# A change to a kernel

A Trainium2 kernel in raw Bass. Each change is traced through the code before it is run; then its result is given, and at the end why.

## The inputs

From the reference program:

~~~python
kernel_name = 'mk_adaln_d1_jaxref_r8_9651f8'
~~~

The reference program's inputs, by name, type and shape:

~~~text
L0_attn_x: float32 [16, 256, 128]
L0_attn_Wq: float32 [128, 128]
L0_attn_bq: float32 [128]
L0_attn_Wk: float32 [128, 128]
L0_attn_bk: float32 [128]
L0_attn_Wv: float32 [128, 128]
L0_attn_bv: float32 [128]
L0_attn_Wo: float32 [128, 128]
L0_attn_bo: float32 [128]
L0_attn_W1: float32 [128, 512]
L0_attn_b1: float32 [512]
L0_attn_W2: float32 [512, 128]
L0_attn_b2: float32 [128]
L0_attn_g1: float32 [128]
L0_attn_beta1: float32 [128]
L0_attn_g2: float32 [128]
L0_attn_beta2: float32 [128]
L0_ffn_W_r: float32 [128, 128]
L0_ffn_W_k: float32 [128, 128]
L0_ffn_W_v: float32 [128, 128]
L0_ffn_mu_r: float32 [128]
L0_ffn_mu_k: float32 [128]
L0_c: float32 [16, 128]
L0_wmod: float32 [128, 768]
~~~

## The kernel

This version passes the check below. Parts that the changes do not touch are left out, as marked.

~~~python
from contextlib import ExitStack
import numpy as np
import concourse.bass as bass
from concourse import mybir
F32 = mybir.dt.float32
BF16 = mybir.dt.bfloat16
ALU = mybir.AluOpType
ACT = mybir.ActivationFunctionType
S, L, D = 16, 256, 128
NC = L // 128
H, DH = 16, 8
# ... lines 12 to 20 stand in the diff
        def sb(name, shape, dt=F32):
            return ctx.enter_context(nc.sbuf_tensor(name, shape, dt))
        def sem(name):
            return ctx.enter_context(nc.semaphore(name))
        banks = [ctx.enter_context(nc.psum_tensor(f"bank{i}", [128, 512], F32)) for i in range(8)]
        kqvo = sb("kqvo", [128, 4, D])
        wk, wq, wv, wo = (kqvo[:, i, :] for i in range(4))
        w12 = sb("w12", [128, 2, FF * 128])
# ... lines 29 to 42 stand in the diff
        silu2 = sb("silu2", [128, S])
        siluT = sb("siluT", [128, S])
        modT = sb("modT", [128, KINDS, S])
        row_in = sb("row_in", [S, 3, D])
        gate_sign = sb("gate_sign", [S, 2, D])
        gate_pos = sb("gate_pos", [S, 2, D])
        gate_size = sb("gate_size", [S, 2, D])
# ... lines 50 to 60 stand in the diff
        n1 = [sb(f"n1_{p}", [128, NC, D]) for p in range(2)]
# ... lines 62 to 68 stand in the diff
        ksum = a_sb[:, D:D + 1]
        kv_raw = sb("kv_raw", [128, D])
        kvs = sb("kvs", [128, D + H])
        den = sb("den", [128, NC, H])
        rden = sb("rden", [128, NC, H])
        att = sb("att", [128, NC, D])
        attT = sb("attT", [128, L])
        ny = sb("ny", [128, NC, D])
        x1T = sb("x1T", [128, L])
        hid = sb("hid", [128, FF, L])
# ... lines 79 to 82 left out
        keepT = sb("keepT", [128, 2, L])
        mixT = sb("mixT", [128, 2, L])
        tanh_r = sb("tanh_r", [128, NC, D])
        relu_k = sb("relu_k", [128, L])
        ksqT = sb("ksqT", [128, L])
        wv_gate = sb("wv_gate", [128, D])
        prod = sb("prod", [128, NC, D])
        out_sb = sb("out_sb", [128, NC, D])
        NORMS = ("n1", "ny", "z", "n3")
        stats = {n: sb(f"stats_{n}", [128, NC, 6]) for n in NORMS}
        mv = {n: sb(f"mv_{n}", [128, NC, 2]) for n in NORMS}
# ... lines 94 to 100 stand in the diff
        gm_in = [sem(f"gm_in{p}") for p in range(2)]
# ... lines 102 to 108 stand in the diff
         kk_mm, kv_mm) = map(sem, ("hT_mm u_mm x1T_mm v_mm k_mm q_mm attT_mm w1a_mm w1b_mm h2T_mm y_mm aks_mm "
                                   "z_mm r_mm kk_mm kv_mm").split())
        (hT_ok, x1T_ok, expk_ok, expq_ok, attT_ok, hida_ok, hidb_ok, keep_ok, a_ok, tanh_ok, reluk_ok, ksq_ok) = map(
            sem, ("hT_ok x1T_ok expk_ok expq_ok attT_ok hida_ok hidb_ok keep_ok a_ok tanh_ok reluk_ok "
                 "ksq_ok").split())
        (n1_ok, ny_ok, n3_ok, k_ok, q_ok, wvm_ok, kvr_ok, den_ok, rden_ok, att_ok, z1_ok, x2_ok, mix_ok,
         prod_ok) = map(sem, ("n1_ok ny_ok n3_ok k_ok q_ok wvm_ok kvr_ok den_ok rden_ok att_ok z1_ok x2_ok mix_ok "
# ... lines 116 to 122 stand in the diff
        out_dram = out.rearrange("s (c p) d -> s p c d", p=128)
        def chunked(bank):
            return bank[:, 0:NC * D].rearrange("p (c d) -> p c d", c=NC)
        def steps(eng, step):
            for t in range(STEPS_DEEP + 1):
                step(0, t)
            with eng.Fori(STEPS_DEEP // 2, S // 2 - 1) as j:
                for off in (1, 2):
                    step(j, off)
            for t in range(S - 1, S + STEPS_DEEP):
                step(0, t)
        def live(j, off):
            return not isinstance(j, int) or 0 <= off < S
        def draining(j, off):
            return isinstance(j, int) and off >= S
        def hidden_bank(j, off):
            return banks[3] if draining(j, off) else banks[6]
        def need(eng, signal, count, most=S):
            if isinstance(count, int):
                count = min(count, most)
                if count <= 0:
                    return
            eng.wait_ge(signal, count)
        block = ctx.enter_context(nc.Block())
# ... lines 147 to 155 stand in the diff
            sp.dma_start(scratch["bv"], bv_rows[:, :]).then_inc(bv_stored, 16)
            sp.wait_ge(bv_stored, 16)
            def load_bv(j, off):
                if not live(j, off):
                    return
                s, p = 2 * j + off, off % 2
                need(sp, kvr_ok, s - 1)
                sp.dma_start(bv_row[p][:, :], scratch["bv"][bass.ds(s, 1), :].broadcast_to([128, D])).then_inc(bv_in[p], 16)
            def load_gm(j, off):
# ... lines 165 to 167 left out
                need(sp, wvg_ok, s - 1)
                sp.dma_start(gm_rows[p][:, :, :],
                             scratch["rows"][bass.ds(s, 1), :, :].broadcast_to([128, 3, D])).then_inc(gm_in[p], 16)
            def store(j, off):
# ... lines 172 to 174 left out
                need(sp, out_ok, s + 1)
                sp.dma_start(out_dram[bass.ds(s, 1), :, :, :].squeeze(0), out_sb[:, :, :]).then_inc(stored, 16)
            load_bv(0, 0)
            load_bv(0, 1)
            sp.wait_ge(gate_ok, 4)
            sp.dma_start(scratch["rows"], mod_rows[:, :, :]).then_inc(rows_stored, 16)
            sp.wait_ge(rows_stored, 16)
            def step(j, off):
                if not isinstance(j, int) or off > 0:
                    load_bv(j, off + 1)
                load_gm(j, off - 2)
                store(j, off - 4)
            steps(sp, step)
            sp.wait_ge(stored, 16 * S)
# ... lines 189 to 204 stand in the diff
            def step(j, off):
                t = 2 * j + off
                sa, sb_, sd, sc = t, t - 1, t - 2, t - 4
                if live(j, off):
# ... lines 209 to 219 stand in the diff
                    if isinstance(j, int) and sc == 0:
                        act.wait_ge(shift_cols, 2)
                    nc.scalar.activation(keepT[:, :, 0:1], modT[:, FIRST:FIRST + 2, bass.ds(sc, 1)], ACT.Copy)
                    for i in range(2):
                        last = nc.scalar.activation(keepT[:, i, 1:L], banks[2][:, 0:L - 1], ACT.Identity,
                                                    scale=mod_col(KEEP + i, sc), bias=mod_col(SB, sc))
                    last.then_inc(keep_ok, 1)
# ... lines 227 to 241 stand in the diff
                    nc.scalar.activation(attT[:, :], banks[0][:, 0:L], ACT.Copy).then_inc(attT_ok, 1)
                if live(j, off - 2):
# ... lines 244 to 250 stand in the diff
                    nc.scalar.activation(a_sb[:, :], banks[3][:, 0:D + 1], ACT.Copy).then_inc(a_ok, 1)
                if live(j, off - 4):
                    need(act, kk_mm, sc + 1)
                    nc.scalar.activation(relu_k[:, :], banks[2][:, 0:L], ACT.Relu).then_inc(reluk_ok, 1)
                    need(act, reluk_ok, sc + 1)
                    nc.scalar.activation(ksqT[:, :], relu_k[:, :], ACT.Square).then_inc(ksq_ok, 1)
                    need(act, prod_ok, sc)
                    need(act, r_mm, sc + 1)
                    nc.scalar.activation(tanh_r[:, :, :], chunked(banks[4]), ACT.Tanh, scale=0.5).then_inc(tanh_ok, 1)
            steps(act, step)
        @block.gpsimd
        def _(pool):
            nc.gpsimd.memset(ident[:, :], 0.0).then_inc(const_pool, 1)
            nc.gpsimd.memset(headmask[:, :, :], 1.0).then_inc(const_pool, 1)
            pool.wait_ge(const_pool, 2)
            nc.gpsimd.affine_select(out=ident[:, :], in_=ident[:, :], compare_op=ALU.not_equal, fill=1.0, base=0,
# ... lines 267 to 272 left out
            pool.dma_start(row_in[:, :, :], a["rows"].rearrange("(a k) d -> a k d", a=1).broadcast_to([S, 3, D])).then_inc(row_loaded, 16)
            pool.wait_ge(const_dve, 5)
            def norm_scale(name, count):
                need(pool, mv_ok[name], count)
                nc.gpsimd.tensor_tensor(vare[name][:, :], mv[name][:, :, 1], eps[:, :], ALU.add).then_inc(vare_ok[name], 1)
                need(pool, vare_ok[name], count)
                nc.gpsimd.tensor_tensor(rstd[name][:, :], vare[name][:, :], power[:, :], ALU.pow).then_inc(rstd_ok[name], 1)
            norm_scale("n1", 1)
            def step(j, off):
                t = 2 * j + off
                sa, sb_, sd, sp_, sc = t, t - 1, t - 2, t - 3, t - 4
                if live(j, off + 1):
                    norm_scale("n1", sa + 2)
                if live(j, off - 4):
                    need(pool, v_mm, sc)
                    if isinstance(j, int) and sc == 0:
# ... lines 289 to 294 stand in the diff
                    need(pool, a_ok, sa + 1)
                    nc.gpsimd.tensor_tensor(kvs[:, D:D + H], headmask[:, :, 0], ksum.broadcast_to([128, H]),
                                            ALU.mult).then_inc(s16_ok, 1)
                if live(j, off - 1):
                    norm_scale("ny", sb_ + 1)
                if live(j, off):
                    need(pool, kvr_ok, sa + 1)
                    nc.gpsimd.tensor_tensor(kvs[:, 0:D], kv_raw[:, :], headmask[:, :, :].rearrange("p h d -> p (h d)"),
                                            ALU.mult).then_inc(kv_ok, 1)
                if live(j, off - 2):
                    need(pool, x2_ok, sd)
                    need(pool, gm_in[off % 2], 16 * (j + (off - 2) // 2 + 1), 16 * S)
                    nc.gpsimd.tensor_tensor(xb[:, :, :], x_all[:, bass.ds(NC * sd, NC), :],
                                            gm_rows[off % 2][:, GB_ROW:GB_ROW + 1, :].broadcast_to([128, NC, D]),
                                            ALU.add).then_inc(xb_ok, 1)
                    norm_scale("z", sd + 1)
                if live(j, off - 4):
                    need(pool, stored, 16 * sc, 16 * S)
                    need(pool, prod_ok, sc + 1)
                    nc.gpsimd.tensor_tensor(out_sb[:, :, :], x2[off % 2][:, :, :], prod[:, :, :],
                                            ALU.add).then_inc(out_ok, 1)
            steps(pool, step)
        @block.vector
        def _(dve):
            nc.vector.memset(ones[:, :], 1.0).then_inc(const_dve, 1)
            nc.vector.memset(neg1[:, :], -1.0).then_inc(const_dve, 1)
            nc.vector.memset(ones3[:, :], 1.0).then_inc(const_dve, 1)
            nc.vector.memset(eps[:, :], EPS_LN).then_inc(const_dve, 1)
            nc.vector.memset(power[:, :], -0.5).then_inc(const_dve, 1)
            def norm_stats(name, source):
                for c in range(NC):
                    ins = nc.vector.bn_stats(stats[name][:, c, :], source(c))
# ... lines 327 to 332 left out
                    ins = nc.vector.bn_aggr(mv[name][:, c, :], stats[name][:, c, :])
                ins.then_inc(mv_ok[name], 1)
            def normalise(name, dest, source, count, signal):
                need(dve, rstd_ok[name], count)
                for c in range(NC):
                    last = nc.vector.tensor_scalar(dest[:, c, :], source(c), mv[name][:, c, 0:1], rstd[name][:, c:c + 1],
                                                   ALU.subtract, ALU.mult)
# ... lines 340 to 346 stand in the diff
                nc.vector.scalar_tensor_tensor(gate_size[:, :, :], raw, -1.0, gate_pos[:, :, :], ALU.mult,
                                               ALU.max).then_inc(gate_ok, 1)
                dve.wait_ge(gate_ok, 2)
                nc.vector.scalar_tensor_tensor(gates[:, :, :], gate_sign[:, :, :], -1.0, gate_size[:, :, :], ALU.add,
                                               ALU.mult).then_inc(gate_ok, 1)
                dve.wait_ge(gate_ok, 3)
                nc.vector.tensor_tensor(mod_rows[:, G_ROW, :], gates[:, 0, :], row_in[:, 0, :], ALU.mult)
                nc.vector.tensor_tensor(mod_rows[:, GB_ROW, :], gates[:, 0, :], row_in[:, 1, :], ALU.mult)
                nc.vector.tensor_scalar(mod_rows[:, GATE_ROW, :], gates[:, 1, :], 0.5, None, ALU.mult).then_inc(gate_ok, 1)
            def x_chunk(j, off):
                return lambda c: x_all[:, bass.ds(NC * (2 * j + off) + c, 1), :].squeeze(1)
            dve.wait_ge(x_in[0], 16)
            norm_stats("n1", x_chunk(0, 0))
            norm_mv("n1", 1)
            dve.wait_ge(tanh_c_ok, 1)
            nc.vector.scalar_tensor_tensor(silu2[:, :], tanh_c[:, :], 1.0, cols[:, 0:S], ALU.add, ALU.mult).then_inc(silu_ok, 1)
            dve.wait_ge(silu_ok, 1)
            nc.vector.tensor_scalar(siluT[:, :], silu2[:, :], 0.5, None, ALU.mult).then_inc(silu_ok, 1)
# ... lines 365 to 396 stand in the diff
                dve.wait_ge(shift_cols, 1)
                nc.vector.tensor_tensor(modT[:, KEEP:KEEP + 2, :], modT[:, CB:CB + 1, :].broadcast_to([128, 2, S]),
                                        modT[:, MOVE:MOVE + 2, :], ALU.subtract).then_inc(shift_cols, 1)
            def step_end(j, off):
                t = 2 * j + off
                sd, sc = t - 2, t - 4
                z = chunked(banks[6])
                if live(j, off - 2):
                    need(dve, z_mm, sd + 1)
                    norm_stats("z", lambda c: z[:, c, :])
                if live(j, off - 4):
                    need(dve, tanh_ok, sc + 1)
                    need(dve, v_mm, sc + 1)
                    nc.vector.scalar_tensor_tensor(prod[:, :, :], tanh_r[:, :, :], 1.0, chunked(banks[5]), ALU.add,
                                                   ALU.mult).then_inc(prod_ok, 1)
                if live(j, off - 2):
                    norm_mv("z", sd + 1)
            def step(j, off):
                t = 2 * j + off
                sa, sb_, sd, sp_, sc = t, t - 1, t - 2, t - 3, t - 4
                u = banks[1][:, 0:NC * (D + H)].rearrange("p (c e) -> p c e", c=NC)
                y = chunked(banks[1])
                z = chunked(banks[6])
                x2_p = x2[(off - 3) % 2]
# ... lines 421 to 428 stand in the diff
                        last = nc.vector.scalar_tensor_tensor(mixT[:, i, :], banks[2][:, 0:L], modT[:, MOVE + i, bass.ds(sc, 1)],
                                                              keepT[:, i, :], ALU.mult, ALU.add)
                    last.then_inc(mix_ok, 1)
                def next_n1():
                    need(dve, aks_mm, sa)
                    normalise("n1", n1[(off + 1) % 2], x_chunk(j, off + 1), sa + 2, n1_ok)
                if live(j, off + 1):
                    if isinstance(j, int) and t in (0, 3):
                        dve.wait_ge(x_in[1 if t == 0 else 2], 16)
                    norm_stats("n1", x_chunk(j, off + 1))
                    need(dve, stats_ok["n1"], sa + 2)
                if live(j, off - 1):
                    need(dve, u_mm, sb_ + 1)
                    nc.vector.tensor_scalar(den[:, :, :], u[:, :, D:D + H], EPS_ATTN, None, ALU.add).then_inc(den_ok, 1)
                if live(j, off + 1):
                    norm_mv("n1")
                if live(j, off - 1):
                    need(dve, den_ok, sb_ + 1)
# ... lines 447 to 449 left out
                if live(j, off - 3):
                    need(dve, rstd_ok["z"], sp_ + 1)
                    for c in range(NC):
                        last = nc.vector.scalar_tensor_tensor(z1[:, c, :], z[:, c, :], mv["z"][:, c, 0:1],
                                                              gm_rows[(off - 3) % 2][:, G_ROW, :], ALU.subtract, ALU.mult)
                    last.then_inc(z1_ok, 1)
                if live(j, off - 1):
                    need(dve, rden_ok, sb_ + 1)
                    for c in range(NC):
                        last = nc.vector.tensor_tensor(att[:, c, :].rearrange("p (h d) -> p h d", h=H),
                                                       u[:, c, 0:D].rearrange("p (h d) -> p h d", h=H),
                                                       rden[:, c, :].unsqueeze(2).broadcast_to([128, H, DH]), ALU.mult)
                    last.then_inc(att_ok, 1)
                if live(j, off):
                    need(dve, expk_ok, sa + 1)
                    nc.vector.scalar_tensor_tensor(k_sb[:, :, :], exp_k[:, :, :], 1.0, chunked(banks[4]), ALU.min,
                                                   ALU.max).then_inc(k_ok, 1)
                if live(j, off - 3):
                    need(dve, xb_ok, sp_ + 1)
                    need(dve, out_ok, sp_ - 1)
                    need(dve, z1_ok, sp_ + 1)
                    for c in range(NC):
                        last = nc.vector.scalar_tensor_tensor(x2_p[:, c, :], z1[:, c, :], rstd["z"][:, c:c + 1],
                                                              xb[:, c, :], ALU.mult, ALU.add)
# ... lines 474 to 480 left out
                if isinstance(j, int) and t < 3:
# ... lines 482 to 484 left out
                if live(j, off - 1):
                    need(dve, y_mm, sb_ + 1)
                    norm_stats("ny", lambda c: y[:, c, :])
                if live(j, off) and not (isinstance(j, int) and t < 3):
                    q_elu()
                if live(j, off - 1):
                    norm_mv("ny", sb_ + 1)
                if live(j, off - 3):
                    need(dve, h2T_mm, sp_)
                    normalise("n3", n3, lambda c: x2_p[:, c, :], sp_ + 1, n3_ok)
                if live(j, off):
                    need(dve, a_ok, sa + 1)
                    need(dve, bv_in[off % 2], 16 * (j + off // 2 + 1), 16 * S)
                    need(dve, kv_mm, sa + 1)
                    nc.vector.scalar_tensor_tensor(kv_raw[:, :], bv_row[off % 2][:, :], ksum, banks[3][:, 0:D],
                                                   ALU.mult, ALU.add).then_inc(kvr_ok, 1)
# ... lines 501 to 507 stand in the diff
        @block.tensor
# ... lines 509 to 525 stand in the diff
                nc.tensor.matmul(banks[3][0:S, 0:D], modT[:, SA, :], wv, start=True, stop=True).then_inc(bv_mm, 1)
            def transpose_in(bank, tile, signal):
# ... lines 528 to 539 stand in the diff
                        last = nc.tensor.matmul(banks[6][:, c * D:(c + 1) * D], hid[:, f, c * 128:(c + 1) * 128], w2[:, f, :],
                                                start=False, stop=(f == FF - 1 and c == NC - 1))
                return last
            def mix_products(j, off):
                sc = 2 * j + off - 4
                if live(j, off - 4):
                    if isinstance(j, int) and sc == 0:
                        pe.wait_ge(mix_loaded, 16)
                    need(pe, mix_ok, sc + 1)
                    nc.tensor.matmul(banks[2][:, 0:L], wkT, mixT[:, 1, :], start=True, stop=True).then_inc(kk_mm, 1)
                    need(pe, k_ok, sc + 5)
                    for c in range(NC):
                        last = nc.tensor.matmul(banks[4][:, c * D:(c + 1) * D], mixT[:, 0, c * 128:(c + 1) * 128], wrT,
                                                start=True, stop=True)
                    last.then_inc(r_mm, 1)
            def step(j, off):
                t = 2 * j + off
                sa, sb_, sd, sc = t, t - 1, t - 2, t - 4
                if live(j, off):
                    need(pe, n1_ok, sa + 1)
                    need(pe, attT_ok, sa - 1)
# ... lines 561 to 567 stand in the diff
                    need(pe, hida_ok, sd)
                    transpose_in(banks[7], ny, x1T_mm)
                if live(j, off - 4):
                    need(pe, n3_ok, sc + 1)
                    need(pe, reluk_ok, sc)
                    transpose_in(banks[2], n3, h2T_mm)
                if live(j, off - 1):
                    need(pe, s16_ok, sb_ + 1)
                    need(pe, kv_ok, sb_ + 1)
                    need(pe, q_ok, sb_ + 1)
                    need(pe, ny_ok, sb_)
                    for c in range(NC):
                        last = nc.tensor.matmul(banks[1][:, c * (D + H):(c + 1) * (D + H)], qT[:, c * 128:(c + 1) * 128],
                                                kvs[:, :], start=True, stop=True)
                    last.then_inc(u_mm, 1)
                if live(j, off):
# ... lines 584 to 601 stand in the diff
                                                start=True, stop=True)
                    last.then_inc(w1a_mm, 1)
                    if draining(j, off):
                        need(pe, kvr_ok, S)
                        need(pe, hidb_ok, sd)
                    else:
                        need(pe, z1_ok, sd)
                    for f in range(2):
                        last = nc.tensor.matmul(hidden_bank(j, off)[:, f * L:(f + 1) * L], w1[:, (2 + f) * 128:(3 + f) * 128],
                                                x1T[:, :], start=True, stop=True)
                    last.then_inc(w1b_mm, 1)
                if draining(j, off):
                    mix_products(j, off)
                if live(j, off - 1):
                    need(pe, att_ok, sb_ + 1)
                    need(pe, hT_ok, sb_ + 2)
                    transpose_in(banks[0], att, attT_mm)
                if live(j, off):
                    need(pe, k_ok, sa + 1)
                    need(pe, kvr_ok, sa)
# ... lines 622 to 648 stand in the diff
                    need(pe, a_ok, sa + 1)
                    need(pe, wvm_ok, sa + 1)
                    nc.tensor.matmul(banks[3][:, 0:D], a_sb[:, 0:D], wv_mod[:, :], start=True, stop=True).then_inc(kv_mm, 1)
                if live(j, off - 2):
                    feed_forward_out(0, 2)
                if live(j, off - 4):
                    need(pe, ksq_ok, sc + 1)
                    need(pe, wvg_ok, sc + 1)
                    need(pe, q_ok, sc + 5)
# ... lines 658 to 661 left out
                if live(j, off - 2):
                    feed_forward_out(2, FF).then_inc(z_mm, 1)
            steps(pe, step)
def kernel(**inputs):
    import concourse.bacc as bacc
    from concourse.bass_utils import run_bass_kernel_spmd
    nc = bacc.Bacc("TRN2", target_bir_lowering=False, num_devices=1)
    attn = {n: inputs[f"L0_attn_{n}"] for n in ("x", "Wq", "bq", "Wk", "bk", "Wv", "bv", "Wo", "bo", "W1", "b1", "W2", "b2",
                                               "g1", "beta1", "g2", "beta2")}
    ffn = {n: inputs[f"L0_ffn_{n}"] for n in ("W_r", "W_k", "W_v", "mu_r", "mu_k")}
    laid_out = {
# ... lines 673 to 684 stand in the diff
    for name, arr in laid_out.items():
        arr = np.ascontiguousarray(arr)
        arrays[f"in_{name}"] = arr
        aps[name] = nc.dram_tensor(f"in_{name}", arr.shape, mybir.dt.from_np(arr.dtype), kind="ExternalInput").ap()
    out = nc.dram_tensor("out", (S, L, D), F32, kind="ExternalOutput").ap()
    scratch = {"bv": nc.dram_tensor("bv_rows_dram", (S, D), F32, kind="Internal").ap(),
               "rows": nc.dram_tensor("mod_rows_dram", (S, 3, D), F32, kind="Internal").ap()}
# ... lines 692 to 694 left out
~~~

## The check

Each version is built for the chip and then run in the instruction-level simulator with its race detector on. The run must end, and the outputs must be finite and agree with the reference within bounds. A version can fail by a data race, a semaphore race, a deadlock, NaN or inf, wrong values, a read of memory that it has not written, or a refusal by the build. The simulator fills memory that was never written with NaN and refuses most reads of bytes that still belong to an earlier tile. The race detector takes semaphore waits and drains, with what follows from them, as order. Queue order serves between TensorE's matmuls and transposes, except in the row-tile case below; on another engine it does not order a compute instruction's write after an earlier compute instruction's read, whatever the distance. It also counts as data races, when nothing orders them, two engines on one PSUM bank and 32-partition quadrant, reads included; two matmuls from different row tiles of one tiling mode into one bank and quadrant; and two Pool instructions in which different Q7 cores both read or both write the same 16 partitions, the cores being counted from each operand's start partition. A wait on an engine's compute instruction covers its earlier compute instructions. Most reads of SBUF or PSUM bytes last written under another tensor's name are refused, padding included.

## Change 1, to the kernel above

~~~diff
--- before.py
+++ after.py
@@ -12,9 +12,10 @@
 FF = 4
 EPS_ATTN = 1e-6
 EPS_LN = 1e-5
-WARM = 7
+WARM = 6
 STEPS_DEEP = 4
-CA, CB, SA, SB, MOVE, KEEP, FIRST, KINDS = 0, 1, 2, 3, 4, 6, 8, 10
+G1, BETA1, MU, B1, BQ, B2, BO, COLS = (S + i for i in (0, 1, 2, 4, 8, 9, 10, 13))
+CA, CB, SA, SB, MOVE, KEEP, FIRST, SABO, KINDS = 0, 1, 2, 3, 4, 6, 8, 10, 11
 G_ROW, GB_ROW, GATE_ROW = range(3)
 def build(nc, a, out, scratch):
     with ExitStack() as ctx:
@@ -29,14 +30,17 @@
         w1, w2 = w12[:, 0, :], w12[:, 1, :].rearrange("p (f d) -> p f d", f=FF)
         mix_w = sb("mix_w", [128, 3, D])
         wrT, wkT, wvT = (mix_w[:, i, :] for i in range(3))
-        cols = sb("cols", [128, S + 8])
+        cols = sb("cols", [128, COLS])
         wmod = sb("wmod", [128, 6 * D])
         ident = sb("ident", [128, 128])
         ones = sb("ones", [128, 1])
         headmask = sb("headmask", [128, H, DH])
         power = sb("power", [128, NC])
         eps = sb("eps", [128, NC])
-        ones3 = sb("ones3", [3, L], BF16)
+        ones3 = sb("ones3", [3, 128], BF16)
+        bq_col = sb("bq_col", [128, 1])
+        b1_cols = sb("b1_cols", [128, FF])
+        beta1_b2 = sb("beta1_b2", [128, 1])
         neg1 = sb("neg1", [128, 1])
         table_load = sb("table_load", [128, 1])
         tanh_c = sb("tanh_c", [128, S])
@@ -50,11 +54,12 @@
         gates = sb("gates", [S, 2, D])
         mod_rows = sb("mod_rows", [S, 3, D])
         bv_rows = sb("bv_rows", [S, D])
-        bias3 = sb("bias3", [3, 4, D])
+        bias3 = sb("bias3", [3, D])
+        bias_k = sb("bias_k", [3, D])
         part_mask = sb("part_mask", [3, 2])
-        high = [sb(f"high{i}", [3, 4, D], BF16) for i in range(2)]
-        rest = sb("rest", [3, 4, D])
-        bias_parts = sb("bias_parts", [3, 4, D], BF16)
+        high = [sb(f"high{i}", [3, D], BF16) for i in range(2)]
+        rest = sb("rest", [3, D])
+        bias_parts = sb("bias_parts", [3, D], BF16)
         x_all = sb("x_all", [128, S * NC, D])
         bv_row = [sb(f"bv_row{p}", [128, D]) for p in range(2)]
         gm_rows = [sb(f"gm_rows{p}", [128, 3, D]) for p in range(2)]
@@ -62,7 +67,9 @@
         hT = [sb(f"hT{p}", [128, L]) for p in range(2)]
         exp_k = sb("exp_k", [128, NC, D])
         k_sb = sb("k_sb", [128, NC, D])
+        k_pair = sb("k_pair", [128, D])
         exp_q = sb("exp_q", [128, L])
+        relu_q = sb("relu_q", [128, L])
         qT = sb("qT", [128, L])
         a_sb = sb("a_sb", [128, D + 1])
         wv_mod = sb("wv_mod", [128, D])
@@ -94,7 +101,8 @@
         vare = {n: sb(f"vare_{n}", [128, NC]) for n in NORMS}
         rstd = {n: sb(f"rstd_{n}", [128, NC]) for n in NORMS}
         x_in = [sem(f"x_in{i}") for i in range(3)]
-        cols_loaded, wmod_loaded, kq_loaded = map(sem, ("cols_loaded", "wmod_loaded", "kq_loaded"))
+        cols_loaded, kq_loaded = sem("cols_loaded"), sem("kq_loaded")
+        wmod_loaded = [sem(f"wmod_loaded{i}") for i in range(2)]
         wvo_loaded, w12_loaded, mix_loaded = map(sem, ("wvo_loaded", "w12_loaded", "mix_loaded"))
         row_loaded, bias_loaded, bv_stored, rows_stored = map(sem, ("row_loaded", "bias_loaded", "bv_stored", "rows_stored"))
         bv_in = [sem(f"bv_in{p}") for p in range(2)]
@@ -102,7 +110,8 @@
         stored = sem("stored")
         const_pool, const_dve = sem("const_pool"), sem("const_dve")
         tanh_c_ok, silu_ok = sem("tanh_c_ok"), sem("silu_ok")
-        cols_mm, gates_mm, bv_mm = sem("cols_mm"), sem("gates_mm"), sem("bv_mm")
+        cols_mm, gates_mm, bv_mm, bias_mm, b1_mm = map(sem, ("cols_mm", "gates_mm", "bv_mm", "bias_mm", "b1_mm"))
+        bq_ok, b1_ok = sem("bq_ok"), sem("b1_ok")
         parts, cols_ok, bv_ok = sem("parts"), sem("cols_ok"), sem("bv_ok")
         gate_ok, shift_cols = sem("gate_ok"), sem("shift_cols")
         (hT_mm, u_mm, x1T_mm, v_mm, k_mm, q_mm, attT_mm, w1a_mm, w1b_mm, h2T_mm, y_mm, aks_mm, z_mm, r_mm,
@@ -116,7 +125,7 @@
                               "prod_ok").split())
         stats_ok = {n: sem(f"stats_ok_{n}") for n in NORMS}
         mv_ok = {n: sem(f"mv_ok_{n}") for n in NORMS}
-        s16_ok, kv_ok, xb_ok, wvg_ok, out_ok = map(sem, "s16_ok kv_ok xb_ok wvg_ok out_ok".split())
+        s16_ok, kv_ok, xb_ok, wvg_ok, out_ok, pair_ok = map(sem, "s16_ok kv_ok xb_ok wvg_ok out_ok pair_ok".split())
         vare_ok = {n: sem(f"vare_ok_{n}") for n in NORMS}
         rstd_ok = {n: sem(f"rstd_ok_{n}") for n in NORMS}
         x_dram = a["x"].rearrange("s (c p) d -> p (s c) d", p=128)
@@ -147,9 +156,11 @@
         @block.sync
         def _(sp):
             sp.dma_start(x_all[:, 0:NC, :], x_dram[:, 0:NC, :]).then_inc(x_in[0], 16)
+            sp.dma_start(wmod[:, 0:2 * D], a["wmod"][:, 0:2 * D]).then_inc(wmod_loaded[0], 16)
             sp.dma_start(kqvo[:, 0:2, :], a["kqvo"][:, 0:2, :]).then_inc(kq_loaded, 16)
             sp.dma_start(kqvo[:, 2:4, :], a["kqvo"][:, 2:4, :]).then_inc(wvo_loaded, 16)
             sp.dma_start(x_all[:, NC:4 * NC, :], x_dram[:, NC:4 * NC, :]).then_inc(x_in[1], 16)
+            sp.dma_start(wmod[:, 2 * D:], a["wmod"][:, 2 * D:]).then_inc(wmod_loaded[1], 16)
             sp.dma_start(w12[:, :, :], a["w12"]).then_inc(w12_loaded, 16)
             sp.dma_start(x_all[:, 4 * NC:, :], x_dram[:, 4 * NC:, :]).then_inc(x_in[2], 16)
             sp.wait_ge(bv_ok, 1)
@@ -189,16 +200,12 @@
         @block.scalar
         def _(act):
             act.dma_start(cols[:, :], a["cols"]).then_inc(cols_loaded, 16)
-            act.dma_start(wmod[:, :], a["wmod"]).then_inc(wmod_loaded, 16)
-            act.dma_start(bias3[:, :, :], a["bias"].rearrange("(a k) d -> a k d", a=1).broadcast_to([3, 4, D])).then_inc(bias_loaded, 16)
             act.wait_ge(const_dve, 2)
             nc.scalar.activation(table_load[:, :], neg1[:, :], ACT.Tanh)
+            act.dma_start(bias3[:, :], a["bk"].rearrange("(a d) -> a d", a=1).broadcast_to([3, D])).then_inc(bias_loaded, 16)
             act.wait_ge(cols_loaded, 16)
             nc.scalar.activation(tanh_c[:, :], cols[:, 0:S], ACT.Tanh, scale=0.5).then_inc(tanh_c_ok, 1)
             act.dma_start(mix_w[:, :, :], a["mix_w"]).then_inc(mix_loaded, 16)
-            def col(i):
-                return cols[:, S + i:S + i + 1]
-            g1_col, beta1_col = col(0), col(1)
             act.wait_ge(cols_ok, 1)
             def mod_col(kind, s):
                 return modT[:, kind, bass.ds(s, 1)]
@@ -209,11 +216,11 @@
                     need(act, y_mm, sa - 1)
                     need(act, hT_mm, sa + 1)
                     nc.scalar.activation(hT[off % 2][:, :], banks[0][:, 0:L], ACT.Identity, scale=mod_col(CA, sa),
-                                         bias=mod_col(SA, sa)).then_inc(hT_ok, 1)
+                                         bias=mod_col(SABO, sa)).then_inc(hT_ok, 1)
                 if live(j, off - 2):
                     need(act, x1T_mm, sd + 1)
-                    nc.scalar.activation(x1T[:, :], banks[7][:, 0:L], ACT.Identity, scale=g1_col,
-                                         bias=beta1_col).then_inc(x1T_ok, 1)
+                    nc.scalar.activation(x1T[:, :], banks[7][:, 0:L], ACT.Identity, scale=cols[:, G1:G1 + 1],
+                                         bias=beta1_b2[:, :]).then_inc(x1T_ok, 1)
                 if live(j, off - 4):
                     need(act, mix_ok, sc)
                     need(act, h2T_mm, sc + 1)
@@ -227,15 +234,21 @@
                 if live(j, off):
                     need(act, k_mm, sa + 1)
                     nc.scalar.activation(exp_k[:, :, :], chunked(banks[4]), ACT.Exp, bias=neg1[:, :]).then_inc(expk_ok, 1)
+                    if isinstance(j, int) and t == 0:
+                        act.wait_ge(bq_ok, 1)
+                    need(act, q_ok, sa)
                     need(act, q_mm, sa + 1)
-                    nc.scalar.activation(exp_q[:, :], banks[5][:, 0:L], ACT.Exp, bias=neg1[:, :]).then_inc(expq_ok, 1)
+                    nc.scalar.activation(exp_q[:, :], banks[5][:, 0:L], ACT.Exp, bias=bq_col[:, :])
+                    nc.scalar.activation(relu_q[:, :], banks[5][:, 0:L], ACT.Relu, bias=bq_col[:, :]).then_inc(expq_ok, 1)
                     act.wait_ge(wvo_loaded, 16)
                     need(act, kv_mm, sa)
                     nc.scalar.activation(wv_mod[:, :], wv, ACT.Copy, scale=mod_col(CA, sa)).then_inc(wvm_ok, 1)
                 if live(j, off - 2):
+                    if isinstance(j, int) and sd == 0:
+                        act.wait_ge(b1_ok, 1)
                     need(act, w1a_mm, sd + 1)
                     for f in range(2):
-                        last = nc.scalar.activation(hid[:, f, :], banks[7][:, f * L:(f + 1) * L], ACT.Relu, bias=col(4 + f))
+                        last = nc.scalar.activation(hid[:, f, :], banks[7][:, f * L:(f + 1) * L], ACT.Relu, bias=b1_cols[:, f:f + 1])
                     last.then_inc(hida_ok, 1)
                 if live(j, off - 1):
                     need(act, attT_mm, sb_ + 1)
@@ -244,7 +257,7 @@
                     need(act, w1b_mm, sd + 1)
                     for f in range(2, FF):
                         last = nc.scalar.activation(hid[:, f, :], hidden_bank(j, off)[:, (f - 2) * L:(f - 1) * L], ACT.Relu,
-                                                    bias=col(4 + f))
+                                                    bias=b1_cols[:, f:f + 1])
                     last.then_inc(hidb_ok, 1)
                 if live(j, off):
                     need(act, aks_mm, sa + 1)
@@ -289,6 +302,10 @@
                         pool.wait_ge(mix_loaded, 16)
                     nc.gpsimd.tensor_tensor(wv_gate[:, :], wvT, gm_rows[off % 2][:, GATE_ROW, :],
                                             ALU.mult).then_inc(wvg_ok, 1)
+                if live(j, off):
+                    need(pool, aks_mm, sa)
+                    need(pool, k_ok, sa + 1)
+                    nc.gpsimd.tensor_tensor(k_pair[:, :], k_sb[:, 0, :], k_sb[:, 1, :], ALU.add).then_inc(pair_ok, 1)
                 if live(j, off - 3):
                     norm_scale("n3", sp_ + 1)
                 if live(j, off):
@@ -340,7 +357,7 @@
                 last.then_inc(signal, 1)
             def gate_rows():
                 dve.wait_ge(gates_mm, 1)
-                raw = banks[2][0:S, 0:2 * D].rearrange("p (k d) -> p k d", k=2)
+                raw = banks[2][0:S, 2 * S:2 * S + 2 * D].rearrange("p (k d) -> p k d", k=2)
                 nc.vector.tensor_scalar(gate_sign[:, :, :], raw, 0.0, 2.0, ALU.is_ge, ALU.mult)
                 nc.vector.tensor_scalar(gate_pos[:, :, :], raw, 0.25, None, ALU.max).then_inc(gate_ok, 1)
                 dve.wait_ge(gate_ok, 1)
@@ -365,32 +382,36 @@
             dve.wait_ge(const_pool, 3)
             nc.vector.tensor_scalar(part_mask[:, 0:1], ident[0:3, 0:1], 1.0, None, ALU.subtract)
             nc.vector.tensor_scalar(part_mask[:, 1:2], ident[0:3, 2:3], -1.0, None, ALU.mult).then_inc(parts, 1)
+            nc.vector.tensor_tensor(beta1_b2[:, :], cols[:, BETA1:BETA1 + 1], cols[:, B2:B2 + 1], ALU.add)
+            dve.wait_ge(cols_mm, 1)
+            nc.vector.tensor_scalar(modT[:, CA, :], banks[1][:, 0:S], 1.0, None, ALU.add)
+            nc.vector.tensor_scalar(modT[:, SABO, :], banks[1][:, S:2 * S], cols[:, BO:BO + 1], None, ALU.add)
+            nc.vector.tensor_copy(modT[:, SA, :], banks[1][:, S:2 * S]).then_inc(cols_ok, 1)
+            normalise("n1", n1[0], x_chunk(0, 0), 1, n1_ok)
+            dve.wait_ge(bias_mm, 1)
+            nc.vector.tensor_tensor(bq_col[:, :], cols[:, BQ:BQ + 1], banks[6][:, 0:1], ALU.subtract).then_inc(bq_ok, 1)
             dve.wait_ge(bias_loaded, 16)
-            nc.vector.tensor_scalar(bias3[:, 0:2, :], bias3[:, 0:2, :], 1.0, None, ALU.add).then_inc(parts, 1)
-            def split_rows(first, last, done):
-                rows = slice(first, last)
-                source = bias3
-                for i in range(2):
-                    dve.wait_ge(parts, done + 2 * i)
-                    nc.vector.tensor_copy(high[i][:, rows, :], source[:, rows, :]).then_inc(parts, 1)
-                    dve.wait_ge(parts, done + 2 * i + 1)
-                    dest = bias_parts if i else rest
-                    nc.vector.scalar_tensor_tensor(dest[:, rows, :], high[i][:, rows, :], part_mask[:, i:i + 1],
-                                                   source[:, rows, :], ALU.mult, ALU.add).then_inc(parts, 1)
-                    source = rest
-            split_rows(0, 2, 2)
-            normalise("n1", n1[0], x_chunk(0, 0), 1, n1_ok)
-            dve.wait_ge(cols_mm, 1)
-            raw_cols = banks[1][:, 0:4 * S].rearrange("p (k s) -> p k s", k=4)
-            nc.vector.tensor_scalar(modT[:, CA:CB + 1, :], raw_cols[:, CA:CB + 1, :], 1.0, None, ALU.add)
-            nc.vector.tensor_copy(modT[:, SA:SB + 1, :], raw_cols[:, SA:SB + 1, :]).then_inc(cols_ok, 1)
+            nc.vector.scalar_tensor_tensor(bias_k[:, :], bias3[:, :], 1.0, banks[6][0:3, D:2 * D], ALU.add,
+                                           ALU.subtract).then_inc(parts, 1)
+            source = bias_k
+            for i in range(2):
+                dve.wait_ge(parts, 2 + 2 * i)
+                nc.vector.tensor_copy(high[i][:, :], source[:, :]).then_inc(parts, 1)
+                dve.wait_ge(parts, 3 + 2 * i)
+                dest = bias_parts if i else rest
+                nc.vector.scalar_tensor_tensor(dest[:, :], high[i][:, :], part_mask[:, i:i + 1], source[:, :], ALU.mult,
+                                               ALU.add).then_inc(parts, 1)
+                source = rest
             dve.wait_ge(row_loaded, 16)
-            gate_rows()
             dve.wait_ge(bv_mm, 1)
             nc.vector.tensor_tensor(bv_rows[:, :], banks[3][0:S, 0:D], row_in[:, 2, :], ALU.add).then_inc(bv_ok, 1)
             def shift_columns():
+                dve.wait_ge(cols_mm, 2)
+                nc.vector.tensor_scalar(modT[:, CB, :], banks[2][:, 0:S], 1.0, None, ALU.add)
+                nc.vector.tensor_copy(modT[:, SB, :], banks[2][:, S:2 * S]).then_inc(cols_ok, 1)
+                dve.wait_ge(cols_ok, 2)
                 for i in range(2):
-                    mu = cols[:, S + 2 + i:S + 3 + i]
+                    mu = cols[:, MU + i:MU + i + 1]
                     nc.vector.tensor_scalar(modT[:, FIRST + i, :], modT[:, SB, :], mu, None, ALU.mult)
                     last = nc.vector.tensor_scalar(modT[:, MOVE + i, :], modT[:, CB, :], mu, None, ALU.mult)
                 last.then_inc(shift_cols, 1)
@@ -421,8 +442,8 @@
                 step_end(j, off - 1)
                 def q_elu():
                     need(dve, expq_ok, sa + 1)
-                    nc.vector.scalar_tensor_tensor(qT[:, :], exp_q[:, :], 1.0, banks[5][:, 0:L], ALU.min,
-                                                   ALU.max).then_inc(q_ok, 1)
+                    nc.vector.scalar_tensor_tensor(qT[:, :], exp_q[:, :], 1.0, relu_q[:, :], ALU.min,
+                                                   ALU.add).then_inc(q_ok, 1)
                 def mix():
                     need(dve, keep_ok, sc + 1)
                     for i in range(2):
@@ -501,7 +522,10 @@
                 if live(j, off - 1):
                     normalise("ny", ny, lambda c: y[:, c, :], sb_ + 1, ny_ok)
                 if isinstance(j, int) and t == 0:
-                    split_rows(2, 4, 6)
+                    gate_rows()
+                if isinstance(j, int) and t == 1:
+                    dve.wait_ge(b1_mm, 1)
+                    nc.vector.tensor_tensor(b1_cols[:, :], cols[:, B1:B1 + FF], banks[6][:, 0:FF], ALU.subtract).then_inc(b1_ok, 1)
                     shift_columns()
             steps(dve, step)
             step_end(0, S + STEPS_DEEP - 1)
@@ -509,17 +533,31 @@
         def _(pe):
             pe.wait_ge(const_pool, 3)
             for _ in range(WARM):
-                nc.tensor.matmul(banks[6][:, 0:128], ident[:, :], ident[:, :], start=True, stop=True)
+                nc.tensor.matmul(banks[7][:, 0:128], ident[:, :], ident[:, :], start=True, stop=True)
+            def modulation_columns(bank, chunks):
+                for i, chunk in enumerate(chunks):
+                    last = nc.tensor.matmul(bank[:, i * S:(i + 1) * S], wmod[:, chunk * D:(chunk + 1) * D], siluT[:, :],
+                                            start=True, stop=True)
+                last.then_inc(cols_mm, 1)
             pe.wait_ge(silu_ok, 2)
-            pe.wait_ge(wmod_loaded, 16)
-            for i, chunk in enumerate((1, 4, 0, 3)):
-                last = nc.tensor.matmul(banks[1][:, i * S:(i + 1) * S], wmod[:, chunk * D:(chunk + 1) * D], siluT[:, :],
-                                        start=True, stop=True)
-            last.then_inc(cols_mm, 1)
-            for i, chunk in enumerate((2, 5)):
-                last = nc.tensor.matmul(banks[2][0:S, i * D:(i + 1) * D], siluT[:, :], wmod[:, chunk * D:(chunk + 1) * D],
-                                        start=True, stop=True)
-            last.then_inc(gates_mm, 1)
+            pe.wait_ge(wmod_loaded[0], 16)
+            modulation_columns(banks[1], (1, 0))
+            pe.wait_ge(kq_loaded, 16)
+            nc.tensor.matmul(banks[6][:, 0:1], wq, cols[:, BO:BO + 1], start=True, stop=True)
+            nc.tensor.matmul(banks[6][0:3, D:2 * D], cols[:, BO:BO + 3], wk, start=True, stop=True).then_inc(bias_mm, 1)
+            def second_modulation():
+                pe.wait_ge(wmod_loaded[1], 16)
+                modulation_columns(banks[2], (4, 3))
+                for i, chunk in enumerate((2, 5)):
+                    last = nc.tensor.matmul(banks[2][0:S, 2 * S + i * D:2 * S + (i + 1) * D], siluT[:, :],
+                                            wmod[:, chunk * D:(chunk + 1) * D], start=True, stop=True)
+                last.then_inc(gates_mm, 1)
+            def hidden_bias():
+                pe.wait_ge(w12_loaded, 16)
+                for f in range(FF):
+                    last = nc.tensor.matmul(banks[6][:, f:f + 1], w1[:, f * 128:(f + 1) * 128], cols[:, B2:B2 + 1],
+                                            start=True, stop=True)
+                last.then_inc(b1_mm, 1)
             def bv_product():
                 pe.wait_ge(cols_ok, 1)
                 pe.wait_ge(wvo_loaded, 16)
@@ -528,12 +566,9 @@
                 for c in range(NC):
                     last = nc.tensor.transpose(bank[:, c * 128:(c + 1) * 128], tile[:, c, :], ident[:, :])
                 last.then_inc(signal, 1)
-            def bias_into(bank, i):
-                nc.tensor.matmul(chunked(bank), ones3[:, 0:128], bias_parts[:, i:i + 1, :].broadcast_to([3, NC, D]),
-                                 start=True, stop=False)
             def residual_into(bank, tileT, c):
                 return nc.tensor.matmul(bank[:, c * D:(c + 1) * D], tileT[:, c * 128:(c + 1) * 128], ident[:, :],
-                                        start=False, stop=False, is_transpose=True)
+                                        start=(c == 0), stop=False, is_transpose=True)
             def feed_forward_out(f0, f1):
                 for f in range(f0, f1):
                     for c in range(NC):
@@ -561,7 +596,6 @@
                     transpose_in(banks[0], n1[off % 2], hT_mm)
                     if isinstance(j, int) and t == 0:
                         bv_product()
-                        pe.wait_ge(kq_loaded, 16)
                         pe.wait_ge(parts, 6)
                 if live(j, off - 2):
                     need(pe, ny_ok, sd + 1)
@@ -584,18 +618,16 @@
                     need(pe, hT_ok, sa + 1)
                     need(pe, k_ok, sa)
                     need(pe, tanh_ok, sa - 4)
-                    bias_into(banks[4], 0)
+                    nc.tensor.matmul(chunked(banks[4]), ones3[:, :], bias_parts[:, :].unsqueeze(1).broadcast_to([3, NC, D]),
+                                     start=True, stop=False)
                     for c in range(NC):
                         last = nc.tensor.matmul(banks[4][:, c * D:(c + 1) * D], hT[off % 2][:, c * 128:(c + 1) * 128],
                                                 wk, start=False, stop=(c == NC - 1))
                     last.then_inc(k_mm, 1)
                     need(pe, q_ok, sa)
                     need(pe, prod_ok, sa - 4)
-                    nc.tensor.matmul(banks[5][:, 0:L], bias_parts[:, 1, :], ones3[:, :], start=True, stop=False)
-                    nc.tensor.matmul(banks[5][:, 0:L], wq, hT[off % 2][:, :], start=False, stop=True).then_inc(q_mm, 1)
-                if live(j, off - 2):
-                    if isinstance(j, int) and sd == 0:
-                        pe.wait_ge(w12_loaded, 16)
+                    nc.tensor.matmul(banks[5][:, 0:L], wq, hT[off % 2][:, :], start=True, stop=True).then_inc(q_mm, 1)
+                if live(j, off - 2):
                     need(pe, x1T_ok, sd + 1)
                     for f in range(2):
                         last = nc.tensor.matmul(banks[7][:, f * L:(f + 1) * L], w1[:, f * 128:(f + 1) * 128], x1T[:, :],
@@ -622,27 +654,26 @@
                     for c in range(NC):
                         nc.tensor.matmul(banks[3][:, 0:D], n1[off % 2][:, c, :], k_sb[:, c, :], start=(c == 0),
                                          stop=(c == NC - 1))
-                    for c in range(NC):
-                        last = nc.tensor.matmul(banks[3][:, D:D + 1], k_sb[:, c, :], ones[:, :], start=(c == 0),
-                                                stop=(c == NC - 1))
-                    last.then_inc(aks_mm, 1)
-                if live(j, off - 1):
-                    if isinstance(j, int) and sb_ == 0:
-                        pe.wait_ge(parts, 10)
+                if live(j, off - 1):
                     need(pe, attT_ok, sb_ + 1)
-                    bias_into(banks[1], 2)
                     for c in range(NC):
                         residual_into(banks[1], hT[(off - 1) % 2], c)
                         last = nc.tensor.matmul(banks[1][:, c * D:(c + 1) * D], attT[:, c * 128:(c + 1) * 128], wo,
                                                 start=False, stop=(c == NC - 1))
                     last.then_inc(y_mm, 1)
+                if live(j, off):
+                    need(pe, pair_ok, sa + 1)
+                    nc.tensor.matmul(banks[3][:, D:D + 1], k_pair[:, :], ones[:, :], start=True, stop=True).then_inc(aks_mm, 1)
+                if isinstance(j, int) and t == 0:
+                    second_modulation()
+                if isinstance(j, int) and t == 1:
+                    hidden_bias()
                 if not draining(j, off):
                     mix_products(j, off)
                 if live(j, off - 2):
                     need(pe, hidb_ok, sd + 1)
                     if draining(j, off):
                         need(pe, z1_ok, sd)
-                    bias_into(banks[6], 3)
                     for c in range(NC):
                         residual_into(banks[6], x1T, c)
                 if live(j, off):
@@ -673,12 +704,13 @@
         "x": attn["x"],
         "wmod": inputs["L0_wmod"],
         "cols": np.concatenate([np.asarray(inputs["L0_c"]).T]
-                               + [np.reshape(v, (-1, 128)).T for v in (attn["g1"], attn["beta1"], ffn["mu_r"],
-                                                                      ffn["mu_k"], attn["b1"])], axis=1),
+                               + [np.reshape(v, (-1, 128)).T for v in (
+                                   attn["g1"], attn["beta1"], ffn["mu_r"], ffn["mu_k"], attn["b1"], attn["bq"],
+                                   attn["b2"], attn["bo"], attn["bo"], attn["bo"])], axis=1),
         "kqvo": np.stack([attn[n] for n in ("Wk", "Wq", "Wv", "Wo")], axis=1),
         "w12": np.stack([attn["W1"], np.reshape(attn["W2"], (FF, 128, D)).transpose(1, 0, 2).reshape(128, FF * D)], axis=1),
         "mix_w": np.stack([np.asarray(ffn[n]).T for n in ("W_r", "W_k", "W_v")], axis=1),
-        "bias": np.stack([attn[n] for n in ("bk", "bq", "bo", "b2")]),
+        "bk": attn["bk"],
         "rows": np.stack([attn[n] for n in ("g2", "beta2", "bv")]),
     }
     arrays, aps = {}, {}
~~~

### Trace

**1. The hunks, in order.**
- Constants: WARM 7→6; column names in `cols` from G1 to COLS=S+13; SABO=10, KINDS=11.
- Buffers: `cols` widened; `ones3` is [3,128]; new `bq_col`, `b1_cols`, `beta1_b2`, `bias_k`, `k_pair`, `relu_q`; bias split buffers become [3,D].
- Semaphores: `wmod_loaded` becomes two; new `bias_mm`, `b1_mm`, `bq_ok`, `b1_ok`, `pair_ok`.
- SP: two `wmod` loads. ACT: loads `bk` only into `bias3`.
- ACT step: hT bias is SABO; x1T bias is `beta1_b2`; `relu_q` added; hid biases come from `b1_cols`.
- Pool: `k_pair`. DVE: gates from bank 2 column 2S; new prologue; q from `relu_q`; `gate_rows` at the end of t=0; b1 correction and `shift_columns` at the end of t=1.
- PE: warmup in bank 7; bias products in bank 6; second modulation at t=0; `hidden_bias` at t=1; bias matmuls dropped from banks 1, 5 and 6; ksum from `k_pair`.
- Host: `cols` and `bk`.

**2. Column layout.** The host concatenates S columns, g1, beta1, mu_r, mu_k, four of b1, bq, b2 and three of bo: 13 extra. Offsets 0,1,2,4,8,9,10 match, and BO:BO+3 is three copies of bo. The layout holds.

**3. Does the algebra keep the values?**
- hT carries +bo. k gets `bk + 1 - bo·Wk`, and its exp still uses neg1.
- q gets `bq - bo·Wq`; min(exp,1)+relu equals the old max form.
- y takes bo through the hT residual.
- x1T carries +b2, b1 loses b2·W1, and z takes b2 through its residual.
- `bv_product` still uses plain SA.

The values agree.

**4. Accumulation bits.** For bank 1, `start=(c == 0)` on the fp32 transpose clears the bank's bits and overwrites columns 0..127. The c=0 matmul with Wo adds there. The c=1 transpose finds clear bits and overwrites, then its matmul adds. Bank 6 does both transposes before `feed_forward_out`. The Trainium skill's PSUM page says an fp32 transpose sets the bits, so the sums stand. The ksum matmul with start=True in bank 3 clears bits but not columns 0..127, whose group is already finished.

**5. Prologue counts.** `parts` goes to 1 with the masks and 2 with `bias_k`; the loop waits 2,3,4,5 and ends at 6. PE waits for 6. DVE reaches 6 before it waits on `bv_mm`, and PE issues `bv_product` before waiting on `parts`, so neither blocks. `cols` is ready for PE by silu_ok → tanh_c_ok → cols_loaded. Bank 6 columns 0 and D..2D are read by DVE after `bias_mm`. Both VectorE operations have only one PSUM input.

**6. k_pair and q buffers.** Pool waits `aks_mm >= sa` before overwriting `k_pair` and `k_ok >= sa+1` before reading `k_sb`. DVE's next `k_sb` write follows the next k_mm, which PE issues after waiting pair_ok. `relu_q` is overwritten after `q_ok >= sa`. At t=0, Pool needs k_ok=1, DVE gives it after expk, and PE then gets pair_ok=1. No cycle appears; y_mm now precedes the pair wait.

**7. Bank 2.** `second_modulation` writes it at PE t=0. DVE reads gates at the end of t=0 and columns at the end of t=1. PE next writes bank 2 at t=4 in `transpose_in(banks[2], n3, h2T_mm)`, after n3_ok=1, which DVE issues in its step 4. Those reads are covered.

**8. Bank 6 at t=1 and t=2.** PE at t=1 writes `banks[6][:, f:f + 1]` and increments b1_mm. DVE, at the end of its step 1 and after `normalise("ny", ...)`, does `dve.wait_ge(b1_mm, 1)` and reads `banks[6][:, 0:FF]` into `b1_cols`, incrementing b1_ok. Call this read R.

At t=2, sd=0, PE writes all of bank 6 with the second hidden half: `hidden_bank(j, off)[:, f * L:(f + 1) * L]`. Its guard outside draining is `need(pe, z1_ok, sd)`, and with count 0 `need` returns without a wait. Does some other wait put R before this write?

PE waits in step 2 up to that write:
- n1_ok ≥3: DVE's `next_n1` of step 1. The lines where it is called are left out, but both gaps (474–480, 482–484) stand before R.
- attT_ok ≥1: ACT step 1.
- ny_ok ≥1: DVE step 1, directly before R.
- s16_ok ≥2 and kv_ok ≥2: Pool step 1, fed by a_ok 2 and kvr_ok 2; kvr is issued before ny's normalise, so before R.
- q_ok ≥2 and k_ok ≥2: DVE step 1, before R.
- hT_ok ≥3: start of ACT step 2, fed by y_mm 1 and hT_mm 3.
- x1T_ok ≥1: ACT step 2, fed by x1T_mm 1.

**9. Could ACT carry R to PE?** ACT waits `b1_ok` only at `sd == 0`, in step 2 after the k and q activations and wv_mod, just before hida. Both hT_ok=3 and x1T_ok=1 are issued earlier in that step. PE does not wait on hida_ok between w1a and w1b; `need(pe, hida_ok, sd)` had count 0. `need(pe, hidb_ok, sd + 1)` is later still, before the residual into bank 6. So b1_ok arrives too late on this path.

**10. Could DVE's step 2 carry it?** Its first signals are stats, mv, den_ok, rden_ok and att_ok for sb_=1. PE waits `att_ok >= 2` only after w1b. n1_ok=4 is awaited at PE t=3, k_ok=3 after w1b. Pool's step 2 signals are not among those awaited either. Nothing orders R before the w1b write.

The two engines touch the same bytes, columns 0..3 of bank 6 in all quadrants: a write after a read on another engine, and a same-bank access pair too. Before the change, no DVE read of bank 6 preceded t=2, so count 0 was harmless.

**11. Remaining places.** Bank 7 warmups and transposes are PE only. `b1_cols` is read by ACT after b1_ok, and `beta1_b2` was written before cols_ok 1. Bank 1's modulation read is covered by cols_ok 1 before `bv_product`.

**12. Weighing.** Values, counts and the dependency cycle check hold. The one open pair is DVE's `b1_cols` read of bank 6 against PE's first w1b matmul at t=2. It lacks order on every schedule, although in time the read probably comes first. A detector that goes by waits should report it, so the forecast is a data race on bank 6.

Verdict before the run: it fails with a data race (chance of passing: 6 in 100).

### Result

The version failed with a data race.

~~~text
PsumBankConflict: PSUM bank conflict (core 0): PE WRITE(bank6) and the earlier DVE READ(bank6) both use PSUM bank 6, partitions 0-31, and nothing orders them: the earlier instruction is DVE instruction #62 and engine PE is only synchronized with DVE instructions through #61.
Prior Instruction I-954 : DVE TensorTensor wait:S[b1_mm]>=1 out=[dt.float32@b1_cols_set:[[4, 128], [1, 4]]] in=[dt.float32@cols_set+20:[[29, 128], [1, 4]], dt.float32@bank6_set:[[512, 128], [1, 4]]] op=AluOpType.subtract  update:S[b1_ok]++1
Current Instruction I-1620 :  PE Matmult out=[dt.float32@bank6_set:[[512, 128], [1, 256]]] in=[dt.float32@x1T_set:[[256, 128], [1, 256]], dt.float32@w12_set+256:[[1024, 128], [1, 128]]] start_tensor_calc=True stop_tensor_calc=True tile_size=(128, 128) tile_position=(0, 0) 
~~~

## Trying a fix

Steps 8 to 10 found this fault: I-954, DVE instruction #62, is the `b1_cols` read, and I-1620 the first w1b matmul. PE knows DVE only through #61. The count-0 `z1_ok` guard needs a `b1_ok` wait beside it, where bank 6 is first overwritten.

~~~diff
--- before.py
+++ after.py
@@ -638,4 +638,6 @@
                         need(pe, hidb_ok, sd)
                     else:
+                        if isinstance(j, int) and sd == 0:
+                            pe.wait_ge(b1_ok, 1)
                         need(pe, z1_ok, sd)
                     for f in range(2):
~~~

The wait puts DVE's only `b1_cols` read before the first w1b write, and queue order extends that to PE's later writes. `b1_ok` rises once, at the end of DVE step 1, and depends on `b1_mm`, which PE issues in its own step 1, so no cycle arises. The bank 2 reads are covered by `n3_ok`. What remains is a second fault, in left-out lines or in values, that the first report hid. Chance of passing: 90 in 100.

The patched version passed the check.

The pass confirms that the added wait orders the read into `b1_cols` before the w1b write and that the run ends without deadlock; the patched version was not run on a chip. The patch cures the fault and keeps the whole change. It gives up only PE's freedom to pass that point at t=2 before DVE's read. The same wait just after `need(pe, x1T_ok, sd + 1)` would also precede the write.

## Why change 1 failed

The deciding rule is in the check's text: two engines on one PSUM bank and 32-partition quadrant need order, reads included. Before the change, DVE's first bank 6 read was the z statistics, so a count of 0 was harmless there. The Trainium skill's PSUM page says that the chip does not arbitrate and that an overlap raises an error and gives wrong reads. A chip is therefore exposed when the timing slips.

The trace in hindsight. The forecast of a data race on bank 6 was right. Steps 8 to 10 decided it, and they hold. The patched version passed, so the check found no second fault behind the first.

Step 7 is false in "which DVE issues in its step 4": `normalise("n3", ...)` uses `sp_ + 1` with `sp_ = t - 3`, so count 1 comes in step 3. Its conclusion stands, since step 3 still follows the reads of steps 0 and 1.

Step 8 rested partly on left-out lines for where `next_n1` and the early `q_elu` are called. The #61 in the message settles that no such wait covers the read.

To carry over. When a change adds an early read of a PSUM bank by another engine, recheck the next TensorE write to that bank in the first trips, where guards such as `need(pe, z1_ok, sd)` have count 0 and wait for nothing.
